# First hand-synchronised version of the whole DLRM tower: embedding gathers, pairwise interactions and the three-layer top MLP

A Trainium2 kernel in raw Bass, reviewed for correctness before it was run.

## The reference

~~~python
import numpy as np
import jax
import jax.numpy as jnp
def _softmax(x, axis=-1):
    return jax.nn.softmax(x, axis=axis)
def _gelu(x):
    return jax.nn.gelu(x, approximate=True)
def _silu(x):
    return jax.nn.silu(x)
def _sigmoid(x):
    return jax.nn.sigmoid(x)
def _layernorm(x, axis=-1, eps=1e-05):
    m = jnp.mean(x, axis=axis, keepdims=True)
    v = jnp.var(x, axis=axis, keepdims=True)
    return (x - m) / jnp.sqrt(v + eps)
def _scatter_add(tgt, idx, src, axis=0):
    return tgt.at[idx].add(src)
def _segment_sum(src, seg, n):
    return jax.ops.segment_sum(src, seg, n)
kernel_name = 'mk_dlrm_tower_d1_rec_r8_ac9934'
def setup_inputs(seed: int=0):
    np.random.seed(seed)
    _w = jnp.asarray
    def _rec_inputs():
        import jax
        import jax.numpy as jnp
        _tk = jax.random.key(seed)
        ids = jnp.stack([jax.random.randint(jax.random.fold_in(_tk, 200 + f), (512,), 0, v, jnp.int32) for f, v in enumerate([125000, 1000, 1000, 1250, 1000, 12500, 12500, 1250, 12500, 1000, 1000, 12500, 12500, 1000, 1000, 12500, 1000, 1000, 12500, 1250, 12500, 1250, 12500, 1000, 1000, 1000])], axis=1)
        tbl_0 = 0.05 * jax.random.normal(jax.random.fold_in(_tk, 500 + 0), (125000, 128), jnp.float32)
        tbl_1 = 0.05 * jax.random.normal(jax.random.fold_in(_tk, 500 + 1), (1000, 128), jnp.float32)
        tbl_2 = 0.05 * jax.random.normal(jax.random.fold_in(_tk, 500 + 2), (1000, 128), jnp.float32)
        tbl_3 = 0.05 * jax.random.normal(jax.random.fold_in(_tk, 500 + 3), (1250, 128), jnp.float32)
        tbl_4 = 0.05 * jax.random.normal(jax.random.fold_in(_tk, 500 + 4), (1000, 128), jnp.float32)
        tbl_5 = 0.05 * jax.random.normal(jax.random.fold_in(_tk, 500 + 5), (12500, 128), jnp.float32)
        tbl_6 = 0.05 * jax.random.normal(jax.random.fold_in(_tk, 500 + 6), (12500, 128), jnp.float32)
        tbl_7 = 0.05 * jax.random.normal(jax.random.fold_in(_tk, 500 + 7), (1250, 128), jnp.float32)
        tbl_8 = 0.05 * jax.random.normal(jax.random.fold_in(_tk, 500 + 8), (12500, 128), jnp.float32)
        tbl_9 = 0.05 * jax.random.normal(jax.random.fold_in(_tk, 500 + 9), (1000, 128), jnp.float32)
        tbl_10 = 0.05 * jax.random.normal(jax.random.fold_in(_tk, 500 + 10), (1000, 128), jnp.float32)
        tbl_11 = 0.05 * jax.random.normal(jax.random.fold_in(_tk, 500 + 11), (12500, 128), jnp.float32)
        tbl_12 = 0.05 * jax.random.normal(jax.random.fold_in(_tk, 500 + 12), (12500, 128), jnp.float32)
        tbl_13 = 0.05 * jax.random.normal(jax.random.fold_in(_tk, 500 + 13), (1000, 128), jnp.float32)
        tbl_14 = 0.05 * jax.random.normal(jax.random.fold_in(_tk, 500 + 14), (1000, 128), jnp.float32)
        tbl_15 = 0.05 * jax.random.normal(jax.random.fold_in(_tk, 500 + 15), (12500, 128), jnp.float32)
        tbl_16 = 0.05 * jax.random.normal(jax.random.fold_in(_tk, 500 + 16), (1000, 128), jnp.float32)
        tbl_17 = 0.05 * jax.random.normal(jax.random.fold_in(_tk, 500 + 17), (1000, 128), jnp.float32)
        tbl_18 = 0.05 * jax.random.normal(jax.random.fold_in(_tk, 500 + 18), (12500, 128), jnp.float32)
        tbl_19 = 0.05 * jax.random.normal(jax.random.fold_in(_tk, 500 + 19), (1250, 128), jnp.float32)
        tbl_20 = 0.05 * jax.random.normal(jax.random.fold_in(_tk, 500 + 20), (12500, 128), jnp.float32)
        tbl_21 = 0.05 * jax.random.normal(jax.random.fold_in(_tk, 500 + 21), (1250, 128), jnp.float32)
        tbl_22 = 0.05 * jax.random.normal(jax.random.fold_in(_tk, 500 + 22), (12500, 128), jnp.float32)
        tbl_23 = 0.05 * jax.random.normal(jax.random.fold_in(_tk, 500 + 23), (1000, 128), jnp.float32)
        tbl_24 = 0.05 * jax.random.normal(jax.random.fold_in(_tk, 500 + 24), (1000, 128), jnp.float32)
        tbl_25 = 0.05 * jax.random.normal(jax.random.fold_in(_tk, 500 + 25), (1000, 128), jnp.float32)
        _rk = jax.random.fold_in(_tk, 7)
        r_dense_features = -0.000520686 + 1.00062 * jax.random.normal(jax.random.fold_in(_rk, 101), (512, 128), jnp.float32)
        W_top1 = 0.0405887 * jax.random.normal(jax.random.fold_in(_tk, 801), (607, 512), jnp.float32)
        W_top2 = 0.0441942 * jax.random.normal(jax.random.fold_in(_tk, 802), (512, 256), jnp.float32)
        W_top3 = 0.0625 * jax.random.normal(jax.random.fold_in(_tk, 803), (256, 1), jnp.float32)
        b_top1 = jnp.zeros((512,), jnp.float32)
        b_top2 = jnp.zeros((256,), jnp.float32)
        return (r_dense_features, ids, tbl_0, tbl_1, tbl_2, tbl_3, tbl_4, tbl_5, tbl_6, tbl_7, tbl_8, tbl_9, tbl_10, tbl_11, tbl_12, tbl_13, tbl_14, tbl_15, tbl_16, tbl_17, tbl_18, tbl_19, tbl_20, tbl_21, tbl_22, tbl_23, tbl_24, tbl_25, W_top1, b_top1, W_top2, b_top2, W_top3)
    r_dense_features, ids, tbl_0, tbl_1, tbl_2, tbl_3, tbl_4, tbl_5, tbl_6, tbl_7, tbl_8, tbl_9, tbl_10, tbl_11, tbl_12, tbl_13, tbl_14, tbl_15, tbl_16, tbl_17, tbl_18, tbl_19, tbl_20, tbl_21, tbl_22, tbl_23, tbl_24, tbl_25, W_top1, b_top1, W_top2, b_top2, W_top3 = _rec_inputs()
    def _L0_rec_setup():
        import jax, jax.numpy as jnp
        import numpy as np
        F = 26
        key = jax.random.key(seed)
        k1, k2 = jax.random.split(key)
        B, D = (2048, 128)
        dense_features = jax.random.normal(k1, (B, D), dtype=jnp.float32)
        sparse_features = jax.random.normal(k2, (B, F, D), dtype=jnp.float32)
        return {'dense_features': dense_features, 'sparse_features': sparse_features}
    _L0_rec_all = _L0_rec_setup()
    _L0_rec_in = {k: v for k, v in _L0_rec_all.items() if k in ()}
    del _L0_rec_all
    return {'r_dense_features': r_dense_features, 'ids': ids, 'tbl_0': tbl_0, 'tbl_1': tbl_1, 'tbl_2': tbl_2, 'tbl_3': tbl_3, 'tbl_4': tbl_4, 'tbl_5': tbl_5, 'tbl_6': tbl_6, 'tbl_7': tbl_7, 'tbl_8': tbl_8, 'tbl_9': tbl_9, 'tbl_10': tbl_10, 'tbl_11': tbl_11, 'tbl_12': tbl_12, 'tbl_13': tbl_13, 'tbl_14': tbl_14, 'tbl_15': tbl_15, 'tbl_16': tbl_16, 'tbl_17': tbl_17, 'tbl_18': tbl_18, 'tbl_19': tbl_19, 'tbl_20': tbl_20, 'tbl_21': tbl_21, 'tbl_22': tbl_22, 'tbl_23': tbl_23, 'tbl_24': tbl_24, 'tbl_25': tbl_25, 'W_top1': W_top1, 'b_top1': b_top1, 'W_top2': W_top2, 'b_top2': b_top2, 'W_top3': W_top3}
def reference(r_dense_features, ids, tbl_0, tbl_1, tbl_2, tbl_3, tbl_4, tbl_5, tbl_6, tbl_7, tbl_8, tbl_9, tbl_10, tbl_11, tbl_12, tbl_13, tbl_14, tbl_15, tbl_16, tbl_17, tbl_18, tbl_19, tbl_20, tbl_21, tbl_22, tbl_23, tbl_24, tbl_25, W_top1, b_top1, W_top2, b_top2, W_top3):
    import jax
    import jax.numpy as jnp
    def _L0_rec_ref(dense_features, sparse_features):
        import jax, jax.numpy as jnp
        import numpy as np
        F = 26
        B, D = dense_features.shape
        combined = jnp.concatenate((dense_features[:, None, :], sparse_features), axis=1)
        interactions = jnp.einsum('bfd,bgd->bfg', combined, combined)
        iu, ju = jnp.triu_indices(F + 1, k=1)
        interactions_flat = interactions[:, iu, ju]
        return jnp.concatenate((dense_features, interactions_flat), axis=1)
    e = jnp.stack([tbl_0[ids[:, 0]], tbl_1[ids[:, 1]], tbl_2[ids[:, 2]], tbl_3[ids[:, 3]], tbl_4[ids[:, 4]], tbl_5[ids[:, 5]], tbl_6[ids[:, 6]], tbl_7[ids[:, 7]], tbl_8[ids[:, 8]], tbl_9[ids[:, 9]], tbl_10[ids[:, 10]], tbl_11[ids[:, 11]], tbl_12[ids[:, 12]], tbl_13[ids[:, 13]], tbl_14[ids[:, 14]], tbl_15[ids[:, 15]], tbl_16[ids[:, 16]], tbl_17[ids[:, 17]], tbl_18[ids[:, 18]], tbl_19[ids[:, 19]], tbl_20[ids[:, 20]], tbl_21[ids[:, 21]], tbl_22[ids[:, 22]], tbl_23[ids[:, 23]], tbl_24[ids[:, 24]], tbl_25[ids[:, 25]]], axis=1)
    z = _L0_rec_ref(r_dense_features, e)
    z = z.reshape(z.shape[0], -1)
    h = jnp.concatenate([z, r_dense_features], axis=1)
    h = jnp.maximum(h @ W_top1 + b_top1, 0.0)
    h = jnp.maximum(h @ W_top2 + b_top2, 0.0)
    y = h @ W_top3
    return y
_drawn_inputs = setup_inputs
def setup_inputs(seed=0):
    import zlib
    import numpy as np
    out = dict(_drawn_inputs(seed))
    spreads = {'b_top1': (0.0, 0.1), 'b_top2': (0.0, 0.1)}
    factors = {}
    for name, (base, spread) in spreads.items():
        noise = np.random.default_rng([zlib.crc32(name.encode()), seed]).standard_normal(out[name].shape)
        drawn = base * np.exp(spread * noise) if base else spread * noise
        out[name] = jnp.asarray(drawn.astype(out[name].dtype))
    for name, factor in factors.items():
        out[name] = (out[name] * factor).astype(out[name].dtype)
    return out
~~~

## The kernel

A first version; none has passed the check yet.

The kernel gathers the 26 embedding rows per sample, transposes each feature to put the embedding dimension on partitions, and forms the pairwise dot products four samples at a time in one packed 128-wide matmul. ScalarE and VectorE share the PSUM evacuations and regroup the products into `z`, so the flattened triangle never has to be built. The triangle is instead expressed by scattering rows of `W_top1` into a zeroed `w_pair`. The two dense slices of the first layer are summed into one weight, and all five engines are ordered by explicit semaphores.

~~~python
from contextlib import ExitStack
import concourse.bass as bass
from concourse import mybir
F32 = mybir.dt.float32
I32 = mybir.dt.int32
ALU = mybir.AluOpType
ACT = mybir.ActivationFunctionType
P = 128
Q = 32
GROUP = 4
PACK = 4
CHUNK = 8
def dlrm_tower(nc, dense, ids, tables, w1, b1, w2, b2, w3, out):
    B, D = dense.shape
    NT = len(tables)
    F = NT + 1
    T = B // P
    N1, N2 = w2.shape
    M1, M2 = N1 // P, N2 // P
    PAIRS = F * (F - 1) // 2
    GROUPS = -(-F // GROUP)
    ZC = -(-(F - 1) // 4)
    CHUNKS = P // (PACK * CHUNK)
    assert D == P and B == T * P and F <= Q and w1.shape[0] == 2 * D + PAIRS
    def quads(c):
        return min(4, F - 1 - 4 * c)
    ctx = ExitStack()
    with ctx:
        def sb(name, shape, dt=F32):
            return ctx.enter_context(nc.sbuf_tensor(name, shape, dt))
        def ps(name, shape):
            return ctx.enter_context(nc.psum_tensor(name, shape, F32))
        def sem(name):
            return ctx.enter_context(nc.semaphore(name))
        ids_sb = sb("ids_sb", [P, T, NT], I32)
        rows = sb("rows", [P, T, F, D])
        ident = sb("ident", [P, P])
        xT = sb("xT", [P, T, P, Q])
        z = sb("z", [P, ZC, B])
        w_pair = sb("w_pair", [P, ZC, N1])
        w_dense = sb("w_dense", [P, N1])
        w_dense2 = sb("w_dense2", [P, N1])
        w2_sb = sb("w2_sb", [P, M1, N2])
        w3_sb = sb("w3_sb", [P, M2])
        b1_sb = sb("b1_sb", [P, M1])
        b2_sb = sb("b2_sb", [P, M2])
        h1 = sb("h1", [P, M1, B])
        h2 = sb("h2", [P, M2, B])
        y = sb("y", [1, P, T])
        turned = [ps(f"turned{i}", [P, GROUP, P]) for i in range(2)]
        gram = [ps(f"gram{i}", [P, CHUNK, P]) for i in range(2)]
        p1 = ps("p1", [P, M1, P])
        p23 = ps("p23", [P, 4, P])
        p2 = p23[:, 0:M2, :]
        p3 = p23[0:1, M2, :]
        ids_in = sem("ids_in")
        dense_in = sem("dense_in")
        small_in = sem("small_in")
        wd_in = sem("wd_in")
        pair_in = sem("pair_in")
        gathered = [[sem(f"gathered{t}_{k}") for k in range(GROUPS)] for t in range(T)]
        ident_zero = sem("ident_zero")
        ident_ready = sem("ident_ready")
        pair_zero = sem("pair_zero")
        pads_zero = sem("pads_zero")
        wd_ready = sem("wd_ready")
        turned_ready = sem("turned_ready")
        xt_act = sem("xt_act")
        xt_dve = sem("xt_dve")
        gram_ready = sem("gram_ready")
        z_act = sem("z_act")
        z_dve = sem("z_dve")
        p1_ready = sem("p1_ready")
        h1_act = sem("h1_act")
        h1_dve = sem("h1_dve")
        p2_ready = sem("p2_ready")
        h2_act = sem("h2_act")
        h2_dve = sem("h2_dve")
        p3_ready = sem("p3_ready")
        y_ready = sem("y_ready")
        out_done = sem("out_done")
        block = ctx.enter_context(nc.Block())
        dense_at = [0, D + PAIRS]
        def pair_loads():
            for f in range(F - 1):
                c, j = divmod(f, 4)
                if j:
                    if quads(c) > j:
                        yield f, j, quads(c) - j, c, 1
                    c += 1
                full = sum(1 for k in range(c, ZC) if quads(k) == 4)
                if full:
                    yield f, 0, 4, c, full
                if c + full < ZC:
                    yield f, 0, quads(c + full), c + full, 1
        n_pair = len(list(pair_loads()))
        @block.sync
        def _(sp):
            sp.dma_start(ids_sb[:, :, :], ids.rearrange("(p t) f -> p t f", t=T)).then_inc(ids_in, 16)
            sp.dma_start(rows[:, :, 0, :], dense.rearrange("(p t) d -> p t d", t=T)).then_inc(dense_in, 16)
            sp.dma_start(w_dense[:, :], w1[0:D, :]).then_inc(wd_in, 16)
            sp.dma_start(w_dense2[:, :], w1[D + PAIRS:2 * D + PAIRS, :]).then_inc(wd_in, 16)
            sp.dma_start(b1_sb[:, :], b1.rearrange("(p m) -> p m", m=M1)).then_inc(small_in, 16)
            sp.dma_start(b2_sb[:, :], b2.rearrange("(p m) -> p m", m=M2)).then_inc(small_in, 16)
            sp.dma_start(w3_sb[:, :], w3.rearrange("(p m) o -> p (m o)", m=M2)).then_inc(small_in, 16)
            sp.dma_start(w2_sb[:, :, :], w2.rearrange("(p m) n -> p m n", m=M1)).then_inc(small_in, 16)
            sp.wait_ge(pair_zero, 1)
            for f, j, nj, c, n in pair_loads():
                pair = D + f * F - f * (f + 1) // 2 - f - 1
                first = pair + 4 * c + j + 1
                src = w1[first:first + 1, :]
                src = bass.AP(src.tensor, src.offset, [[N1, nj], [4 * N1, n], [1, N1]])
                sp.dma_start(w_pair[Q * j + f:Q * (j + nj - 1) + f + 1:Q, c:c + n, :], src).then_inc(pair_in, 16)
            sp.wait_ge(y_ready, T)
            sp.dma_start(out.rearrange("b o -> o b"), y[:, :, :].rearrange("o p t -> o (p t)")).then_inc(out_done, 16)
            sp.wait_ge(out_done, 16)
        @block.gpsimd
        def _(pool):
            pool.memset(ident[:, :], 0.0).then_inc(ident_zero, 1)
            pool.wait_ge(ident_zero, 1)
            pool.affine_select(out=ident[:, :], in_=ident[:, :], compare_op=ALU.not_equal, fill=1.0,
                               base=0, pattern=[[-1, P]], channel_multiplier=1).then_inc(ident_ready, 1)
            pool.wait_ge(ids_in, 16)
            for t in range(T):
                for f in range(1, F):
                    pool.indirect_dma_start(
                        rows[:, t, f, :], None, tables[f - 1],
                        bass.IndirectOffsetOnAxis(ap=ids_sb[:, t, f - 1:f], axis=0),
                    ).then_inc(gathered[t][f // GROUP], 16)
        def group(k):
            return range(GROUP * k, min(GROUP * (k + 1), F))
        def collect(eng, copy, t, k, done):
            i = t * GROUPS + k
            n = len(group(k))
            eng.wait_ge(turned_ready, i + 1)
            copy(xT[:, t, :, GROUP * k:GROUP * k + n], turned[i % 2][:, 0:n, :].rearrange("p f b -> p b f")).then_inc(done, 1)
        def regroup(eng, copy, t, m, samples, done):
            n = t * CHUNKS + m
            eng.wait_ge(gram_ready, n + 1)
            for s in samples:
                for j in range(4):
                    nc_j = sum(1 for c in range(ZC) if quads(c) > j)
                    g0 = F * s + j + 1
                    src = gram[n % 2][Q * s:Q * (s + 1), :, g0:g0 + 4 * (nc_j - 1) + 1:4]
                    at = t * P + PACK * CHUNK * m + s
                    dst = z[Q * j:Q * (j + 1), 0:nc_j, at:at + PACK * (CHUNK - 1) + 1:PACK]
                    last = copy(dst, src.rearrange("p q c -> p c q"))
            last.then_inc(done, 1)
        @block.scalar
        def _(act):
            def copy(dst, src):
                return nc.scalar.activation(dst, src, ACT.Copy)
            for t in range(T):
                at = slice(t * P, (t + 1) * P)
                for k in range(GROUPS):
                    if (t * GROUPS + k) % 2 == 0:
                        collect(act, copy, t, k, xt_act)
                for m in range(CHUNKS):
                    regroup(act, copy, t, m, (2, 3), z_act)
                if t == 0:
                    act.wait_ge(small_in, 64)
                act.wait_ge(p1_ready, t + 1)
                for m in range(M1 // 2, M1):
                    last = nc.scalar.activation(h1[:, m, at], p1[:, m, :], ACT.Relu, bias=b1_sb[:, m:m + 1])
                last.then_inc(h1_act, 1)
                act.wait_ge(p2_ready, t + 1)
                nc.scalar.activation(h2[:, 1, at], p2[:, 1, :], ACT.Relu, bias=b2_sb[:, 1:2]).then_inc(h2_act, 1)
        @block.vector
        def _(dve):
            def copy(dst, src):
                return nc.vector.tensor_copy(dst, src)
            nc.vector.memset(w_pair[:, :, :], 0.0).then_inc(pair_zero, 1)
            for t in range(T):
                last = nc.vector.memset(xT[:, t, :, F:Q], 0.0)
            last.then_inc(pads_zero, 1)
            dve.wait_ge(wd_in, 32)
            nc.vector.tensor_tensor(w_dense[:, :], w_dense[:, :], w_dense2[:, :], ALU.add).then_inc(wd_ready, 1)
            for t in range(T):
                at = slice(t * P, (t + 1) * P)
                for k in range(GROUPS):
                    if (t * GROUPS + k) % 2 == 1:
                        collect(dve, copy, t, k, xt_dve)
                for m in range(CHUNKS):
                    regroup(dve, copy, t, m, (0, 1), z_dve)
                if t == 0:
                    dve.wait_ge(small_in, 64)
                dve.wait_ge(p1_ready, t + 1)
                for m in range(M1 // 2):
                    last = nc.vector.tensor_scalar(h1[:, m, at], p1[:, m, :], b1_sb[:, m:m + 1], 0.0, ALU.add, ALU.max)
                last.then_inc(h1_dve, 1)
                dve.wait_ge(p2_ready, t + 1)
                nc.vector.tensor_scalar(h2[:, 0, at], p2[:, 0, :], b2_sb[:, 0:1], 0.0, ALU.add, ALU.max).then_inc(h2_dve, 1)
                dve.wait_ge(p3_ready, t + 1)
                nc.vector.tensor_copy(y[:, :, t], p3).then_inc(y_ready, 1)
        @block.tensor
        def _(pe):
            pe.wait_ge(ident_ready, 1)
            pe.wait_ge(dense_in, 16)
            pe.wait_ge(pads_zero, 1)
            def transposes(t, k):
                i = t * GROUPS + k
                tabled = sum(1 for f in group(k) if f >= 1)
                pe.wait_ge(gathered[t][k], 16 * tabled)
                if i >= 2:
                    pe.wait_ge(xt_dve if i % 2 else xt_act, i // 2)
                for n, f in enumerate(group(k)):
                    last = nc.tensor.transpose(turned[i % 2][:, n, :], rows[:, t, f, :], ident[:, :])
                last.then_inc(turned_ready, 1)
            def grams(t, m):
                n = t * CHUNKS + m
                if m == 0:
                    pe.wait_ge(xt_act, (GROUPS * (t + 1) + 1) // 2)
                    pe.wait_ge(xt_dve, GROUPS * (t + 1) // 2)
                if n >= 2:
                    pe.wait_ge(z_act, n - 1)
                    pe.wait_ge(z_dve, n - 1)
                for i in range(CHUNK):
                    at = PACK * (CHUNK * m + i)
                    four = xT[:, t, at:at + PACK, :]
                    last = nc.tensor.matmul(gram[n % 2][:, i, 0:PACK * F].rearrange("p (s g) -> p s g", s=PACK),
                                            four.rearrange("p s f -> p (s f)"), four[:, :, 0:F], start=True, stop=True)
                last.then_inc(gram_ready, 1)
            def layer1(t):
                if t == 0:
                    pe.wait_ge(wd_ready, 1)
                    pe.wait_ge(pair_in, 16 * n_pair)
                else:
                    pe.wait_ge(h1_act, t)
                    pe.wait_ge(h1_dve, t)
                dense_T = xT[:, t, :, 0]
                for m in range(M1):
                    nc.tensor.matmul(p1[:, m, :], w_dense[:, m:N1:M1], dense_T, start=(m == 0), stop=False,
                                     skip_group_check=True)
                pe.wait_ge(z_act, CHUNKS * (t + 1))
                pe.wait_ge(z_dve, CHUNKS * (t + 1))
                for c in range(ZC):
                    rows_c = Q * quads(c)
                    for m in range(M1):
                        last = nc.tensor.matmul(p1[:, m, :], w_pair[0:rows_c, c, m:N1:M1],
                                                z[0:rows_c, c, t * P:(t + 1) * P],
                                                start=False, stop=(c == ZC - 1), skip_group_check=True)
                last.then_inc(p1_ready, 1)
            def layers23(t):
                at = slice(t * P, (t + 1) * P)
                if t == 0:
                    pe.wait_ge(small_in, 64)
                pe.wait_ge(h1_act, t + 1)
                pe.wait_ge(h1_dve, t + 1)
                if t >= 1:
                    pe.wait_ge(y_ready, t)
                for m in range(M2):
                    for k in range(M1):
                        last = nc.tensor.matmul(p2[:, m, :], w2_sb[:, k, m:N2:M2], h1[:, k, at],
                                                start=(k == 0), stop=(k == M1 - 1))
                last.then_inc(p2_ready, 1)
                pe.wait_ge(h2_act, t + 1)
                pe.wait_ge(h2_dve, t + 1)
                for k in range(M2):
                    last = nc.tensor.matmul(p3, w3_sb[:, k:k + 1], h2[:, k, at], start=(k == 0), stop=(k == M2 - 1))
                last.then_inc(p3_ready, 1)
            for t in range(T):
                for k in range(GROUPS):
                    transposes(t, k)
                for m in range(CHUNKS):
                    grams(t, m)
                layer1(t)
                layers23(t)
_TABLES = [f"tbl_{i}" for i in range(26)]
_INS = ["r_dense_features", "ids", *_TABLES, "W_top1", "b_top1", "W_top2", "b_top2", "W_top3"]
def kernel(**inputs):
    import numpy as _np
    import concourse.bacc as _bacc
    from concourse import mybir as _mybir
    from concourse.bass_utils import run_bass_kernel_spmd as _run
    nc = _bacc.Bacc("TRN2", target_bir_lowering=False, num_devices=1)
    arrays, ap = {}, {}
    for name in _INS:
        a = _np.ascontiguousarray(inputs[name])
        arrays[f"in_{name}"] = a
        ap[name] = nc.dram_tensor(f"in_{name}", a.shape, _mybir.dt.from_np(a.dtype), kind="ExternalInput").ap()
    batch = inputs["ids"].shape[0]
    out = nc.dram_tensor("out_y", (batch, 1), _mybir.dt.float32, kind="ExternalOutput").ap()
    dlrm_tower(nc, ap["r_dense_features"], ap["ids"], [ap[n] for n in _TABLES], ap["W_top1"], ap["b_top1"],
               ap["W_top2"], ap["b_top2"], ap["W_top3"], out)
    r = _run(nc, [arrays], core_ids=[0])
    return r.results[0]["out_y"]
~~~

## The check

The check is the build for the chip, then a run in the instruction-level simulator with its race detector on. The run must end, and the outputs must be finite and agree with the reference within bounds. The ways it can end:

A. it passes
B. a data race: two accesses to the same memory (SBUF, PSUM or DRAM) that nothing orders, a PSUM bank conflict among them
C. a semaphore race: a wait that different increments can meet, or an increment or clear that is not ordered with a wait and can change what the wait sees
D. deadlock or hang: instructions wait on each other for ever, whether the build finds the cycle, the simulator stops, or the run times out
E. NaN or inf turns up in an output or on the way
F. wrong values: finite, but they differ from the reference by more than the check allows
G. a read of memory that was never written or still holds another tile's data, or an access out of bounds
H. the build refuses the kernel: no space, an operand or instruction that the hardware rules do not allow, or a check of the builder such as low-precision accumulation
I. the chip stops the program with an error

## The review, before the run

Sizes: T=4, F=27, GROUPS=7, ZC=7, CHUNKS=4, M1=4, M2=2.

**Space.** SBUF comes to about 173,000 bytes per partition, which fits. PSUM uses two banks for `turned`, four for `gram`, one for `p1` and one for `p23`, so exactly eight.

**Indices.** Sample b = 4p+t is used alike for `ids`, `dense` and `y`. Hidden units p*M+m agree among the strided weight columns, the biases, `w2_sb` and `w3_sb`. The pair row is `D + f*F - f*(f+1)//2 - f - 1 + g` with g=4c+j+1, which matches `triu_indices`. For f=25 the only load is j=1, c=6, so g=26. `regroup` reads columns up to 81+26=107, and the matmul writes 108. For c=6 only 64 rows of `z` are written, and `rows_c` is 64. Lower-triangle entries of `z` are finite and meet zero weights. The pads of `xT` are zeroed behind `pads_zero`.

**DMA counts.** `small_in` 64, `wd_in` 32 and `pair_in` 16·65=1040 are each waited at their full total. Each `gathered[t][k]` gets 3 or 4 gathers, matching `16 * tabled`. `w_pair` loads wait for `pair_zero` and cover disjoint rows. Their destination steps 32 partitions in dim 0, a mild builder risk.

**`turned`.** PE writes slot i after `xt_dve if i % 2 else xt_act` reaches i//2, which is exactly the evacuation of i-2. ACT and DVE read different banks.

**`gram`.** Slot n waits for `z_act` and `z_dve` at n-1, the count after chunk n-2. ACT reads partitions 64–127 and DVE reads 0–63. They share banks but not 32-partition quadrants.

**Accumulation in `p1`.** Only m=0 has `start`. That clears the written-bits of the whole bank, so m=1..3 overwrite first and then accumulate. `p2` finishes one group before opening the next. `p3` starts after both h2 counts, and the next `p2` waits for `y_ready`. No PE write overlaps a reader of its bank.

**Progress.** Per tile, each engine follows the order transposes, grams, layer 1, layers 2 and 3. No wait depends on a later step of the same chain. The SP output waits for `y_ready` at 4, and DVE gives four increments.

**Same-engine hazards.** Pool waits on `ident_zero` between the memset and the select. No other engine reads back what it has just written, apart from ordinary PE accumulation.

**Least trusted: the two readers of `p1` and `p2`.** `p1` is `[P, M1, P]` fp32, 4·128·4 = 2048 bytes, exactly one bank. After `p1_ready` reaches t+1, ACT runs `nc.scalar.activation(h1[:, m, at], p1[:, m, :], ...)` for m=2,3. After the same count, DVE runs `nc.vector.tensor_scalar(h1[:, m, at], p1[:, m, :], ...)` for m=0,1. Both span all 128 partitions of that bank. Both are released by the same PE increment, and neither waits for the other.

The columns are disjoint, so there is no byte overlap. The Trainium skill's "PSUM — Partial Sum Buffer" page, however, sets the limit per bank and 32-partition quadrant. It states that a ScalarE read beside a VectorE read collides even at disjoint columns, and mostly returns wrong data.

The pattern repeats in `p23`, where ACT reads `p2[:, 1, :]` while DVE reads `p2[:, 0, :]`, again over all partitions and both after `p2_ready`. The `gram` split by quadrant avoids this; the split by column does not. An order between the two engines, or separate banks, would be needed, and all eight banks are taken.

The doubt is whether the race detector counts two reads of one bank as a conflict. If it only considers pairs with a write, nothing else found here would stop the version. A detector that uses bounding ranges would also object to the interleaved `xT` and `z` writes.

**Numerics.** Everything is fp32 and nothing can overflow.

Chances: A 0.38, B 0.50, C 0.01, D 0.02, E 0.01, F 0.02, G 0.01, H 0.04, I 0.01.

Forecast: B.

## The result

The version failed with a data race.

~~~text
PsumBankConflict: PSUM bank conflict (core 0): Activation READ(p1) and the earlier DVE READ(p1) both use PSUM bank 6, partitions 0-31, and nothing orders them: the earlier instruction is DVE instruction #43 and engine Activation is only synchronized with DVE instructions through #41. Two engines may not access one 2048-byte PSUM bank within the same 32-partition quadrant at the same time, reads included and whether or not their bytes overlap (here partitions 0-127 on DVE and 0-127 on Activation): the bank is one single-ported RAM per partition and the hardware does not arbitrate. On trn2 the NEFF runs to completion and NRT reports TRAINIUM_NC_ERROR_TYPE_PSUM_COLLISION (NRT_EXEC_COMPLETED_WITH_ERR, code 1004), a colliding read can return corrupted data and a colliding Activation or DVE write is mostly dropped; measured for every pairing of a PE write, an Activation read or write and a DVE read or write in one block, clean across quadrants and across banks. Order the two with a semaphore wait, or put them on different banks. (neuron-cc's scheduler fences such pairs, in a pass concourse does not run; Tile serializes the accesses to each PSUM bank.)
Prior Instruction I-698 : DVE TensorScalarPtr out=[dt.float32@h1_set+512:[[2048, 128], [1, 128]]] in=[dt.float32@p1_set+128:[[512, 128], [1, 128]], dt.float32@b1_sb_set+1:[[4, 128], [1, 1]], 0] op0=AluOpType.add reverse0=False op1=AluOpType.max reverse1=False apply_transpose=False is_tensor_scalar_addr=False is_scalar_tensor_tensor=False is_tensor_tensor_scan=False negate_second_output=False  update:S[h1_dve]++1
Current Instruction I-497 : ACT Activation wait:S[p1_ready]>=1 out=[dt.float32@h1_set+1024:[[2048, 128], [1, 128]]] in=[dt.float32@p1_set+256:[[512, 128], [1, 128]], dt.float32@b1_sb_set+2:[[4, 128], [1, 1]], 1, 0] func=ActivationFunctionType.Relu 
~~~

## The repair

A later version passed the same check. Against the failing version:

~~~diff
--- before.py
+++ after.py
@@ -21,7 +21,7 @@
     GROUPS = -(-F // GROUP)
     ZC = -(-(F - 1) // 4)
     CHUNKS = P // (PACK * CHUNK)
-    assert D == P and B == T * P and F <= Q and w1.shape[0] == 2 * D + PAIRS
+    assert M1 == 4 and M2 == 2 and D == P and B == T * P and F <= Q and w1.shape[0] == 2 * D + PAIRS
     def quads(c):
         return min(4, F - 1 - 4 * c)
     ctx = ExitStack()
@@ -49,10 +49,11 @@
         y = sb("y", [1, P, T])
         turned = [ps(f"turned{i}", [P, GROUP, P]) for i in range(2)]
         gram = [ps(f"gram{i}", [P, CHUNK, P]) for i in range(2)]
-        p1 = ps("p1", [P, M1, P])
-        p23 = ps("p23", [P, 4, P])
-        p2 = p23[:, 0:M2, :]
-        p3 = p23[0:1, M2, :]
+        mlp = [ps(f"mlp{e}", [P, 4, P]) for e in range(2)]
+        H1 = M1 // 2
+        p1 = [mlp[m // H1][:, m % H1, :] for m in range(M1)]
+        p2 = [mlp[m][:, H1, :] for m in range(M2)]
+        p3 = mlp[0][0:1, H1 + 1, :]
         ids_in = sem("ids_in")
         dense_in = sem("dense_in")
         small_in = sem("small_in")
@@ -160,11 +161,11 @@
                 if t == 0:
                     act.wait_ge(small_in, 64)
                 act.wait_ge(p1_ready, t + 1)
-                for m in range(M1 // 2, M1):
-                    last = nc.scalar.activation(h1[:, m, at], p1[:, m, :], ACT.Relu, bias=b1_sb[:, m:m + 1])
+                for m in range(H1, M1):
+                    last = nc.scalar.activation(h1[:, m, at], p1[m], ACT.Relu, bias=b1_sb[:, m:m + 1])
                 last.then_inc(h1_act, 1)
                 act.wait_ge(p2_ready, t + 1)
-                nc.scalar.activation(h2[:, 1, at], p2[:, 1, :], ACT.Relu, bias=b2_sb[:, 1:2]).then_inc(h2_act, 1)
+                nc.scalar.activation(h2[:, 1, at], p2[1], ACT.Relu, bias=b2_sb[:, 1:2]).then_inc(h2_act, 1)
         @block.vector
         def _(dve):
             def copy(dst, src):
@@ -185,11 +186,11 @@
                 if t == 0:
                     dve.wait_ge(small_in, 64)
                 dve.wait_ge(p1_ready, t + 1)
-                for m in range(M1 // 2):
-                    last = nc.vector.tensor_scalar(h1[:, m, at], p1[:, m, :], b1_sb[:, m:m + 1], 0.0, ALU.add, ALU.max)
+                for m in range(H1):
+                    last = nc.vector.tensor_scalar(h1[:, m, at], p1[m], b1_sb[:, m:m + 1], 0.0, ALU.add, ALU.max)
                 last.then_inc(h1_dve, 1)
                 dve.wait_ge(p2_ready, t + 1)
-                nc.vector.tensor_scalar(h2[:, 0, at], p2[:, 0, :], b2_sb[:, 0:1], 0.0, ALU.add, ALU.max).then_inc(h2_dve, 1)
+                nc.vector.tensor_scalar(h2[:, 0, at], p2[0], b2_sb[:, 0:1], 0.0, ALU.add, ALU.max).then_inc(h2_dve, 1)
                 dve.wait_ge(p3_ready, t + 1)
                 nc.vector.tensor_copy(y[:, :, t], p3).then_inc(y_ready, 1)
         @block.tensor
@@ -229,14 +230,14 @@
                     pe.wait_ge(h1_dve, t)
                 dense_T = xT[:, t, :, 0]
                 for m in range(M1):
-                    nc.tensor.matmul(p1[:, m, :], w_dense[:, m:N1:M1], dense_T, start=(m == 0), stop=False,
+                    nc.tensor.matmul(p1[m], w_dense[:, m:N1:M1], dense_T, start=(m % H1 == 0), stop=False,
                                      skip_group_check=True)
                 pe.wait_ge(z_act, CHUNKS * (t + 1))
                 pe.wait_ge(z_dve, CHUNKS * (t + 1))
                 for c in range(ZC):
                     rows_c = Q * quads(c)
                     for m in range(M1):
-                        last = nc.tensor.matmul(p1[:, m, :], w_pair[0:rows_c, c, m:N1:M1],
+                        last = nc.tensor.matmul(p1[m], w_pair[0:rows_c, c, m:N1:M1],
                                                 z[0:rows_c, c, t * P:(t + 1) * P],
                                                 start=False, stop=(c == ZC - 1), skip_group_check=True)
                 last.then_inc(p1_ready, 1)
@@ -250,7 +251,7 @@
                     pe.wait_ge(y_ready, t)
                 for m in range(M2):
                     for k in range(M1):
-                        last = nc.tensor.matmul(p2[:, m, :], w2_sb[:, k, m:N2:M2], h1[:, k, at],
+                        last = nc.tensor.matmul(p2[m], w2_sb[:, k, m:N2:M2], h1[:, k, at],
                                                 start=(k == 0), stop=(k == M1 - 1))
                 last.then_inc(p2_ready, 1)
                 pe.wait_ge(h2_act, t + 1)
~~~

## Which parts matter

Each of these was run through the same check:

- only the part of the repair at lines 24 to 24 (from `assert D == P and B == T * P and F <= Q and w1.shape[0] == 2 * D + PAI`) of the failing version: failed with a data race, as before
- only the part of the repair at lines 239 to 253 (from `last = nc.tensor.matmul(p1[:, m, :], w_pair[0:rows_c, c, m:N1:M1],`) of the failing version: was refused by the build ("AssertionError: matmul output partition dimension mismatch: expected 128 (lhsT free dimension), but got 4 /   line 283, in kernel: dlrm_tower(nc, ap["r_dense_features"], ap["ids"], [ap[n] for n in _TABLES], ap["W_top1"], ap["b_top1"], /   line 195, in dlrm_tower: @block.tensor")
- the repair without its part at lines 24 to 24 (from `assert D == P and B == T * P and F <= Q and w1.shape[0] == 2 * D + PAI`) of the failing version: passed the check

## Why

**The fault.** `p1 = ps("p1", [P, M1, P])` holds 4·128 fp32 values, or 2048 bytes per partition: one whole PSUM bank. The two `turned` tensors take one bank each and the two `gram` tensors two each, so `p1` is the seventh, which agrees with the tool's "PSUM bank 6".

Two engines empty that bank, split by column. DVE runs `nc.vector.tensor_scalar(h1[:, m, at], p1[:, m, :], ...)` for m=0,1. ACT runs `nc.scalar.activation(h1[:, m, at], p1[:, m, :], ...)` for m=2,3. Each first waits for `p1_ready` at `t + 1`, and neither waits for the other. The bytes are disjoint, but both reads cover partitions 0-127 of one bank, and the rule goes by bank and 32-partition quadrant.

**How the message comes about.** ACT's instruction waits for `S[p1_ready]>=1`, so t=0, and its input `p1_set+256` is m=2. DVE's input `p1_set+128` is m=1.

Count DVE's instructions from 1, leaving the waits aside. There is one memset of `w_pair`, four of `xT` and one add, making 6. The collects for i=1,3,5 make 9. The regroups are 4 chunks · 2 samples · 4 values of j = 32, which makes 41. The m=0 read of `p1` is then #42 and the m=1 read is #43.

PE waits for `z_dve` at 4 before the matmul that raises `p1_ready`. ACT therefore inherits order through #41, the last regroup, and nothing later. This is the tool's "only synchronized with DVE instructions through #41".

`p23` has the same shape of fault. DVE reads `p2[:, 0, :]` and ACT reads `p2[:, 1, :]`, both released by `p2_ready`, in one bank. The run stopped before any report on it, so a version that repairs only `p1` is not run.

**The repair.** The two banks of `p1` and `p23` are dealt out again by reader. `mlp[0]` holds p1[0], p1[1], p2[0] and p3, all read by DVE. `mlp[1]` holds p1[2], p1[3] and p2[1], all read by ACT. The two engines no longer touch a common bank here, so this cures the fault rather than hiding it. The reader and matmul lines change mostly to the new list form `p1[m]`, `p2[m]`.

The change to `start=(m % H1 == 0)` belongs to the move. One `start` clears the written-bits of one bank only, and the four outputs now lie in two, so m=0 and m=2 both need it. Keeping `start=(m == 0)` in the new layout is not run.

Sharing `mlp[0]` between p3 and the next tile's p1 needs no new wait. PE waits in `grams` for `xt_dve` increments that DVE makes after its copy of `p3` into `y`.

**What the runs of parts decide.** The assert alone failed with the same kind of race, and the repair without it passed, so it has nothing to do with the cure. It only pins the shapes that the layout assumes. The part at lines 239 to 253 alone was refused, because without the lists `p1[m]` indexes the tensor's partition dimension and leaves 4 as the first size. That refusal says nothing about the race.

**Not settled.** No run separates the move of `p1` from the move of `p2`, or tests a semaphore between the two readers in place of the move.

## On a chip

It can do harm on a chip whenever the two reads overlap in time, which is likely because one PE increment releases both engines. The Trainium skill's "PSUM — Partial Sum Buffer" page reports that a ScalarE read beside a VectorE read in one bank and quadrant raised the collision error on every execute of a test that made the two streams overlap, at disjoint columns too, and that colliding readers mostly get wrong data. The tool message agrees that such a pair collides and says that a colliding read can return corrupted data; no run on a chip is shown for this kernel.

## The review in hindsight

The review was right, and the deciding step was to treat the column split as no protection: "Both are released by the same PE increment, and neither waits for the other." It also set this against `gram`, where the split is by quadrant, and found the second instance in `p23`. Its open doubt, whether a pair of reads counts as a conflict, is closed by the message's "reads included".

Two smaller points can be corrected. The remark that an order or separate banks would be needed, "and all eight banks are taken", makes the second route look closed, yet the repair uses no more banks: it deals the existing two out by reader. The worry that a detector with bounding ranges would object to the interleaved `xT` and `z` writes is answered by the passing version, which keeps those writes.

## What to carry to other kernels

When two engines share the evacuation of a PSUM tensor, list for each engine the banks and 32-partition quadrants it reads, and require a wait between them or disjoint sets; disjoint columns of one bank are not enough, even for two reads. If the banks are all in use, group the tensors by the engine that reads them before looking for more space, and check again that each PE write into a regrouped bank is ordered with the readers of every tensor now in it, and that no `start` there clears the bits of a group still open. When an accumulation group moves from one bank to two, recount the `start` flags, since each clears the written-bits of one bank only, in the quadrants its matmul writes.
